# A change to a kernel

A Trainium2 kernel in Tile. Each change is traced through the code before it is run; then its result is given, and at the end why.

## The inputs

The reference program's inputs, by name, type and shape:

~~~text
x: float32 [1250, 512]
src: int32 [41250]
dst: int32 [41250]
edge_attr_4: float32 [41250, 4]
edge_attr_8: float32 [41250, 8]
L0_gnn_W_up0: float32 [128, 128]
L0_gnn_W_up1: float32 [128, 128]
L0_gnn_W_mlp1: float32 [8, 64]
L0_gnn_W_mlp2: float32 [64, 64]
L0_gnn_W_mlp3: float32 [64, 64]
L0_gnn_W_mlp4: float32 [64, 512]
L0_gnn_W_out0: float32 [256, 128]
L0_gnn_W_out1: float32 [256, 128]
L0_mix_Wq: float32 [512, 512]
L0_mix_bq: float32 [512]
L0_mix_Wk: float32 [512, 512]
L0_mix_bk: float32 [512]
L0_mix_Wv: float32 [512, 512]
L0_mix_bv: float32 [512]
L0_mix_Wl: float32 [512, 512]
L0_mix_bl: float32 [512]
L0_ffn_ln_g: float32 [512]
L0_ffn_ln_b: float32 [512]
L0_ffn_w_r: float32 [8, 512]
L0_ffn_b_r: float32 [8]
L0_ffn_W1: float32 [8, 512, 2048]
L0_ffn_b1: float32 [8, 2048]
L0_ffn_W2: float32 [8, 2048, 512]
L0_ffn_b2: float32 [8, 512]
L1_gnn_W1: float32 [512, 1024]
L1_gnn_b1: float32 [1024]
L1_gnn_W2: float32 [1024, 512]
L1_gnn_b2: float32 [512]
L1_mix_w_qkv: float32 [512, 1536]
L1_mix_w_out: float32 [512, 512]
L1_mix_b_out: float32 [512]
L1_mix_ln_scale: float32 [512]
L1_ffn_router_w: float32 [11, 512]
L1_ffn_W1: float32 [6, 512, 341]
L1_ffn_b1: float32 [6, 341]
L1_ffn_W2: float32 [6, 341, 512]
L1_ffn_b2: float32 [6, 512]
~~~

## The kernel

This version passes the check below. Parts that the changes do not touch are left out, as marked.

~~~python
import math
from contextlib import ExitStack
import numpy as np
import concourse.bass as bass
import concourse.tile as tile
from concourse import mybir
from concourse._compat import with_exitstack
F32 = mybir.dt.float32
I32 = mybir.dt.int32
AF = mybir.ActivationFunctionType
OP = mybir.AluOpType
AX = mybir.AxisListType
PSUM = bass.MemoryType.PSUM
DRAM = bass.MemoryType.DRAM
N = 1250
D = 512
P = 128
R = 125
NT = N // R
CH = [(0, 500), (500, 1000), (1000, 1250)]
NE = 41250
ET = -(-NE // P)
GT = 8
EG = -(-ET // GT)
HID = 64
NTAB = 2
AP_ = 1280
A_TRASH = N * AP_
SILU_2MOM = 1.679177
EPS = 1e-5
E0, F0 = 8, 2048
E1, F1 = 6, 341
NP1 = 11
PARTS = [(6,), (5, 1), (4, 2), (4, 1, 1), (3, 3), (3, 2, 1), (3, 1, 1, 1), (2, 2, 2), (2, 2, 1, 1),
         (2, 1, 1, 1, 1), (1, 1, 1, 1, 1, 1)]
@with_exitstack
def tile_graph_layers(ctx: ExitStack, tc: tile.TileContext, i: dict, out: bass.AP):
    nc = tc.nc
    V, S, T, G = nc.vector, nc.scalar, nc.tensor, nc.gpsimd
    def pool(stack, name, bufs=1, space=None):
        return stack.enter_context(tc.tile_pool(name=name, bufs=bufs, **({"space": space} if space else {})))
    dram = pool(ctx, "dram", space=DRAM)
    cst = pool(ctx, "cst")
    wp = pool(ctx, "w", bufs=4)
    psum = pool(ctx, "psum", space=PSUM)
    def mm_tile(name):
        return psum.tile([P, 512], F32, tag="mm", bufs=3, name=name)
    def in_tile(name):
        return psum.tile([P, 512], F32, tag="in", bufs=2, name=name)
    def tr_tile(name):
        return psum.tile([P, 512], F32, tag="tr", bufs=2, name=name)
    def row_bcast(dst, src):
        nc.sync.dma_start(dst, bass.AP(tensor=src.tensor, offset=src.offset, ap=[[0, dst.shape[0]], [1, src.shape[-1]]]))
    def load_w(src, kt=4, f=512):
        w = wp.tile([P, 4, 512], F32, tag="w", name="w")
        nc.sync.dma_start(w[:, :kt, :f], src.rearrange("(k p) f -> p k f", p=P))
        return w
    jp = cst.tile([P, P], I32, name="jp")
    G.iota(jp, pattern=[[1, P]], base=0, channel_multiplier=-1)
    ident = cst.tile([P, P], F32, name="ident")
    V.tensor_scalar(ident, jp, 0.0, None, op0=OP.is_equal)
    eps = cst.tile([P, 1], F32, name="eps")
    V.memset(eps, EPS)
    X = cst.tile([P, NT, D], F32, name="X")
    for t in range(NT):
        nc.sync.dma_start(X[:R, t, :], i["x"][t * R:(t + 1) * R, :])
    flip = [0]
    def evict(dst, src):
        flip[0] ^= 1
        if flip[0]:
            V.tensor_copy(dst, src)
        else:
            S.copy(dst, src)
    def norm_stats(sp, src, name):
        st = sp.tile([P, V.BN_STATS_DIM], F32, tag="bst", bufs=3, name=f"{name}s")
        V.bn_stats(st[:R], src)
        mv = sp.tile([P, V.BN_AGGR_DIM], F32, tag="bmv", bufs=3, name=f"{name}m")
        V.bn_aggr(mv[:R], st[:R])
        rs = sp.tile([P, 1], F32, tag="brs", bufs=3, name=f"{name}r")
        S.activation(rs[:R], mv[:R, 1:2], AF.Sqrt, bias=eps[:R], scale=1.0)
        V.reciprocal(rs[:R], rs[:R])
        return mv, rs
    def norm(sp, dst, src, name):
        mv, rs = norm_stats(sp, src, name)
        V.tensor_scalar(dst, src, mv[:R, 0:1], rs[:R], op0=OP.subtract, op1=OP.mult)
    def transposed(dst, src, t):
        ps = tr_tile("ptr")
        v = ps[:, :4 * R].rearrange("p (k r) -> p k r", k=4)
        for k in range(4):
            T.transpose(v[:, k, :], src[:, k * P:(k + 1) * P], ident[:R, :R])
        evict(dst[:, :, t * R:(t + 1) * R], v)
    xup = dram.tile([N, D], F32, name="xup")
    agg = [dram.tile([N + P, 1024], F32, name=f"agg{n}") for n in range(NTAB)]
    adj = [dram.tile([A_TRASH + P, 1], F32, name=f"adj{n}") for n in range(NTAB)]
    with ExitStack() as s0:
        ec = pool(s0, "ec")
        ew = pool(s0, "ew", bufs=2)
        zero = ec.tile([P, 512], F32, name="zero")
        V.memset(zero, 0.0)
        def clear(flat, n):
            v = flat.rearrange("(p f) -> p f", p=P)
            f = n // P
            for a in range(0, f, 512):
                b = min(f, a + 512)
                nc.sync.dma_start(v[:, a:b], zero[:, :b - a])
        for n in range(NTAB):
            clear(agg[n].rearrange("a b -> (a b)"), (N + P) * 1024)
            clear(adj[n].rearrange("a b -> (a b)"), A_TRASH + P)
        wu = ec.tile([P, 2, P], F32, name="wu")
        nc.sync.dma_start(wu[:, 0, :], i["L0_gnn_W_up0"])
        nc.sync.dma_start(wu[:, 1, :], i["L0_gnn_W_up1"])
        xT = ec.tile([P, 4, N], F32, name="xT")
        for t in range(NT):
            xn = ew.tile([P, D], F32, tag="xn", name="xn")
            norm(ew, xn[:R], X[:R, t, :], "n0")
            transposed(xT, xn[:R], t)
            ps = tr_tile("pu1")
            v = ps[:, :3 * R].rearrange("p (m r) -> p m r", m=3)
            vec = xn[:R, P:].rearrange("p (u m) -> p m u", m=3)
            for m in range(3):
                T.transpose(v[:, m, :], vec[:, m, :], ident[:R, :R])
            xu = ew.tile([P, 3, R], F32, tag="xu", name="xu")
            evict(xu, v)
            pu = mm_tile("pu")
            T.matmul(pu[:R, :P], xT[:, 0, t * R:(t + 1) * R], wu[:, 0, :], start=True, stop=True)
            for m in range(3):
                T.matmul(pu[:R, (m + 1) * P:(m + 2) * P], xu[:, m, :], wu[:, 1, :], start=True, stop=True)
            us = ew.tile([P, D], F32, tag="us", name="us")
            S.mul(us[:R], pu[:R], 1.0 / math.sqrt(P))
            nc.sync.dma_start(xup[t * R:(t + 1) * R, :], us[:R])
        srcc = ec.tile([P, ET], I32, name="srcc")
        nc.sync.dma_start(srcc, i["src_cols"])
        dstc = ec.tile([P, ET], I32, name="dstc")
        nc.sync.dma_start(dstc, i["dst_cols"])
        y4 = ec.tile([P, ET, 4], F32, name="y4")
        nc.sync.dma_start(y4, i["edge_attr_4"])
        w1b = ec.tile([16, P], F32, name="w1b")
        w2b = ec.tile([P, P], F32, name="w2b")
        w3b = ec.tile([P, P], F32, name="w3b")
        w4b = ec.tile([P, 512], F32, name="w4b")
        for w, k, n in ((w1b, 8, "L0_gnn_W_mlp1"), (w2b, HID, "L0_gnn_W_mlp2"), (w3b, HID, "L0_gnn_W_mlp3")):
            V.memset(w, 0.0)
            for h in range(2):
                nc.sync.dma_start(w[h * k:(h + 1) * k, h * HID:(h + 1) * HID], i[n])
        for h in range(2):
            nc.sync.dma_start(w4b[h * HID:(h + 1) * HID, :], i["L0_gnn_W_mlp4"])
        tri = ec.tile([P, P], F32, name="tri")
        V.tensor_scalar(tri, jp, 0.0, None, op0=OP.is_lt)
        pcol = ec.tile([P, 1], I32, name="pcol")
        G.iota(pcol, pattern=[[0, 1]], base=0, channel_multiplier=1)
        trash = ec.tile([P, 2], F32, name="trash")
        V.tensor_scalar(trash[:, 0:1], pcol, float(N), None, op0=OP.add)
        V.tensor_scalar(trash[:, 1:2], pcol, float(A_TRASH), None, op0=OP.add)
        dstf = ec.tile([P, ET], F32, name="dstf")
        V.tensor_copy(dstf, dstc)
        srcf = ec.tile([P, ET], F32, name="srcf")
        V.tensor_copy(srcf, srcc)
        key = ec.tile([P, ET], F32, name="key")
        V.scalar_tensor_tensor(key, srcf, float(AP_), dstf, op0=OP.mult, op1=OP.add)
        away = ec.tile([P, 2, ET], F32, name="away")
        V.tensor_scalar(away[:, 0, :], dstf, -1.0, trash[:, 0:1], op0=OP.mult, op1=OP.add)
        V.tensor_scalar(away[:, 1, :], key, -1.0, trash[:, 1:2], op0=OP.mult, op1=OP.add)
        def bcast_edges(name, g, n):
            r = ew.tile([P, GT * P], I32, tag=name, name=name)
            s = i[name]
            nc.sync.dma_start(r[:, :n * P], bass.AP(tensor=s.tensor, offset=s.offset + g * GT * P,
                                                    ap=[[0, P], [1, n * P]]))
            return r
        def settle(t, msg, mine, idx):
            sm = ew.tile([P, 2, 512], F32, tag="sm", bufs=3, name="sm")
            mf = msg.rearrange("p a u -> p (a u)")
            for a in range(2):
                pd = mm_tile("pd")
                T.matmul(pd, mine, mf[:, a * 512:(a + 1) * 512], start=True, stop=True)
                S.copy(sm[:, a, :], pd)
            G.indirect_dma_start(
                out=agg[t % NTAB][:, :], out_offset=bass.IndirectOffsetOnAxis(ap=idx, axis=0),
                in_=sm.rearrange("p a f -> p (a f)"), in_offset=None, compute_op=OP.add)
        before = None
        for g in range(EG):
            n = min(GT, ET - g * GT)
            g0 = g * GT
            ef = ew.tile([16, 512], F32, tag="ef", name="ef")
# ... lines 184 to 187 left out
            for w, c in ((w1b, 1.0 / math.sqrt(8.0)), (w2b, SILU_2MOM / 8.0), (w3b, SILU_2MOM / 8.0)):
                ph = tr_tile("ph")
                T.matmul(ph, w, h, start=True, stop=True)
                h = ew.tile([P, 512], F32, tag="h", bufs=4, name="h")
                S.activation(h, ph, AF.Silu, scale=c)
            same = ew.tile([P, GT, P], F32, tag="same", name="same")
            jnk = ew.tile([P, P], F32, tag="jnk", name="jnk")
            both = ew.tile([P, P], F32, tag="both", name="both")
            cnt = ew.tile([P, 3, GT], F32, tag="cnt", bufs=3, name="cnt")
# ... lines 197 to 205 left out
            mv = ew.tile([P, 2, GT], F32, tag="mv", name="mv")
            idx = ew.tile([P, 2, GT], I32, tag="idx", bufs=3, name="idx")
# ... lines 208 to 210 left out
            for j in range(n):
# ... lines 212 to 215 left out
                sg = ew.tile([P, D], F32, tag="sg", bufs=4, name="sg")
# ... lines 217 to 223 left out
                msg = ew.tile([P, 8, P], F32, tag="msg", bufs=2, name="msg")
                s1 = sg[:, P:].rearrange("p (m u) -> p m u", m=3)
                w_ = [pw[:, a * P:(a + 1) * P] for a in range(4)]
                tm = ew.tile([P, 2, P], F32, tag="tm", name="tm")
# ... lines 228 to 244 left out
        bkv = ec.tile([P, 3, D], F32, name="bkv")
        for a, b in enumerate(("L0_mix_bk", "L0_mix_bv", "L0_mix_bl")):
            row_bcast(bkv[:, a, :], i[b])
        bq = ec.tile([P, 4], F32, name="bq")
        nc.sync.dma_start(bq, i["L0_mix_bq"])
        kvp = psum.tile([P, 4, P], F32, tag="acc", name="kvp")
        for t in range(NT):
            kv = []
            for a, w in enumerate((wk, wv)):
# ... lines 254 to 256 left out
                ks = ew.tile([P, D], F32, tag=f"kv{a}", name=f"kv{a}")
# ... lines 258 to 263 left out
        kvb = ec.tile([P, 4, P], F32, name="kvb")
        V.memset(kvb, 0.0)
        for h in range(2):
            hs = slice(h * 64, (h + 1) * 64)
            V.tensor_scalar(kvb[hs, :, hs], kvp[hs, :, hs], 1.0 / math.sqrt(N), None, op0=OP.mult)
        for c0, c1 in CH:
            c = c1 - c0
            qT = ew.tile([P, 4, 500], F32, tag="qT", bufs=1, name="qT")
            oT = ew.tile([P, 4, 500], F32, tag="oT", bufs=1, name="oT")
            for f in range(4):
                pq = in_tile("pq")
                for k in range(4):
                    T.matmul(pq[:, :c], wq[:, k, f * P:(f + 1) * P], xT[:, k, c0:c1], start=k == 0, stop=k == 3)
                S.activation(qT[:, f, :c], pq[:, :c], AF.Identity, bias=bq[:, f:f + 1], scale=1.0)
                po = mm_tile("po")
                T.matmul(po[:, :c], kvb[:, f, :], qT[:, f, :c], start=True, stop=True)
                V.tensor_copy(oT[:, f, :c], po[:, :c])
            for t in range(c0 // R, c1 // R):
                r0 = t * R - c0
                py = mm_tile("py")
                for f in range(4):
                    T.matmul(py[:R], oT[:, f, r0:r0 + R], wl[:, f, :], start=f == 0, stop=f == 3)
                V.tensor_tensor(X[:R, t, :], py[:R], X[:R, t, :], op=OP.add)
    with ExitStack() as s0:
        oc = pool(s0, "oc")
        ow = pool(s0, "ow", bufs=2)
        wo = oc.tile([P, 2, 2, P], F32, name="wo")
        for a, b in enumerate(("L0_gnn_W_out0", "L0_gnn_W_out1")):
            nc.sync.dma_start(wo[:, a, :, :], i[b].rearrange("(k p) f -> p k f", p=P))
        cout = SILU_2MOM / 8.0 / 16.0 / 10.0
        for t in range(NT):
            ag = [ow.tile([P, 1024], F32, tag=f"ag{n}", name=f"ag{n}") for n in range(NTAB)]
            for n in range(NTAB):
                nc.sync.dma_start(ag[n][:R], agg[n][t * R:(t + 1) * R, :])
            for n in range(1, NTAB):
                V.tensor_tensor(ag[0][:R], ag[0][:R], ag[n][:R], op=OP.add)
            mT = ow.tile([P, 8, R], F32, tag="mT", name="mT")
            for a in range(2):
                ps = tr_tile("pm")
                v = ps[:, :4 * R].rearrange("p (k r) -> p k r", k=4)
                for k in range(4):
                    c = (4 * a + k) * P
                    T.transpose(v[:, k, :], ag[0][:R, c:c + P], ident[:R, :R])
                evict(mT[:, 4 * a:4 * a + 4, :], v)
            pz = mm_tile("pz")
            for o, w, blocks in ((0, 0, (0, 1)), (1, 1, (2, 5)), (2, 1, (3, 6)), (3, 1, (4, 7))):
                for k, b in enumerate(blocks):
                    T.matmul(pz[:R, o * P:(o + 1) * P], mT[:, b, :], wo[:, w, k, :], start=k == 0, stop=k == 1)
            V.scalar_tensor_tensor(X[:R, t, :P], pz[:R, :P], cout, X[:R, t, :P], op0=OP.mult, op1=OP.add)
            xv = X[:R, t, P:].rearrange("p (v m) -> p m v", m=3)
            V.scalar_tensor_tensor(xv, pz[:R, P:].rearrange("p (m v) -> p m v", m=3), cout, xv,
                                   op0=OP.mult, op1=OP.add)
    with ExitStack() as s1:
        xp = pool(s1, "xp")
        XN = xp.tile([P, NT, D], F32, name="XN")
        with ExitStack() as s2:
            ap = pool(s2, "adj")
            At = ap.tile([P, NT, N], F32, name="At")
            with ExitStack() as s3:
                fc = pool(s3, "fc")
                fw = pool(s3, "fw", bufs=2)
                lng = fc.tile([P, 2, D], F32, name="lng")
                row_bcast(lng[:, 0, :], i["L0_ffn_ln_g"])
                row_bcast(lng[:, 1, :], i["L0_ffn_ln_b"])
                wr = fc.tile([P, 4, E0], F32, name="wr")
                nc.sync.dma_start(wr, i["L0_ffn_w_r"].rearrange("(k p) e -> p k e", p=P))
                br = fc.tile([P, E0], F32, name="br")
                row_bcast(br, i["L0_ffn_b_r"])
                b1 = fc.tile([P, E0, 16], F32, name="b1")
                nc.sync.dma_start(b1, i["L0_ffn_b1"])
                b2 = fc.tile([E0, D], F32, name="b2")
                nc.sync.dma_start(b2, i["L0_ffn_b2"])
                hT = fc.tile([P, 4, N], F32, name="hT")
                lg = fc.tile([P, NT, E0], F32, name="lg")
                for t in range(NT):
                    u = fw.tile([P, D], F32, tag="u", name="u")
                    norm(fw, u[:R], X[:R, t, :], "n1")
                    hh = fw.tile([P, D], F32, tag="hh", name="hh")
                    norm(fw, hh[:R], u[:R], "n2")
                    V.tensor_tensor(hh[:R], hh[:R], lng[:R, 0, :], op=OP.mult)
                    V.tensor_tensor(hh[:R], hh[:R], lng[:R, 1, :], op=OP.add)
                    V.tensor_tensor(X[:R, t, :], X[:R, t, :], u[:R], op=OP.add)
                    transposed(hT, hh[:R], t)
                    pl = tr_tile("pl")
                    for k in range(4):
                        T.matmul(pl[:R, :E0], hT[:, k, t * R:(t + 1) * R], wr[:, k, :], start=k == 0, stop=k == 3)
                    V.tensor_tensor(lg[:R, t, :], pl[:R, :E0], br[:R], op=OP.add)
                gates = fc.tile([P, NT, E0], F32, name="gates")
                top2(nc, fc, lg[:R], gates[:R], R, NT, E0, softmax=True)
                for t in range(NT):
                    pg = tr_tile("pg")
                    T.transpose(pg[:E0, :R], gates[:R, t, :], ident[:R, :R])
                    gT = fw.tile([E0, R], F32, tag="gT", name="gT")
                    V.tensor_copy(gT, pg[:E0, :R])
                    pb = mm_tile("pb")
                    T.matmul(pb[:R], gT, b2, start=True, stop=True)
                    V.tensor_tensor(X[:R, t, :], pb[:R], X[:R, t, :], op=OP.add)
                for e in range(E0):
                    for q in range(4):
                        wa = load_w(i["L0_ffn_W1"][e, :, q * 512:(q + 1) * 512])
                        wb = load_w(i["L0_ffn_W2"][e, q * 512:(q + 1) * 512, :])
                        for c0, c1 in CH:
                            c = c1 - c0
                            hd = fw.tile([P, 4, 500], F32, tag="hd", bufs=3, name="hd")
                            for f in range(4):
                                ph = in_tile("phd")
                                for k in range(4):
                                    T.matmul(ph[:, :c], wa[:, k, f * P:(f + 1) * P], hT[:, k, c0:c1],
                                             start=k == 0, stop=k == 3)
                                S.activation(hd[:, f, :c], ph[:, :c], AF.Gelu,
                                             bias=b1[:, e, 4 * q + f:4 * q + f + 1], scale=1.0)
                            for t in range(c0 // R, c1 // R):
                                r0 = t * R - c0
                                py = mm_tile("pye")
                                for f in range(4):
                                    T.matmul(py[:R], hd[:, f, r0:r0 + R], wb[:, f, :], start=f == 0, stop=f == 3)
                                V.scalar_tensor_tensor(X[:R, t, :], py[:R], gates[:R, t, e:e + 1], X[:R, t, :],
                                                       op0=OP.mult, op1=OP.add)
            with ExitStack() as s3:
                gc = pool(s3, "gc")
                gw = pool(s3, "gw", bufs=2)
                ones = gc.tile([P, P], F32, name="ones")
                V.memset(ones, 1.0)
                av = [a[:A_TRASH, :].rearrange("(r c) o -> r (c o)", c=AP_) for a in adj]
                for s in range(NT):
                    nc.sync.dma_start(At[:R, s, :], av[0][s * R:(s + 1) * R, :N])
                    for n in range(1, NTAB):
                        for a in range(0, N, 625):
                            at = gw.tile([P, 625], F32, tag="at", name="at")
                            nc.sync.dma_start(at[:R], av[n][s * R:(s + 1) * R, a:a + 625])
                            V.tensor_tensor(At[:R, s, a:a + 625], At[:R, s, a:a + 625], at[:R], op=OP.add)
                    V.tensor_tensor(At[:R, s, s * R:(s + 1) * R], At[:R, s, s * R:(s + 1) * R], ident[:R, :R], op=OP.add)
                dr = gc.tile([P, N], F32, name="dr")
                for c0, c1 in CH:
                    pdg = in_tile("pdg")
                    for s in range(NT):
                        T.matmul(pdg[:, :c1 - c0], ones[:R, :], At[:R, s, c0:c1], start=s == 0, stop=s == NT - 1)
                    S.activation(dr[:, c0:c1], pdg[:, :c1 - c0], AF.Sqrt)
                V.reciprocal(dr, dr)
                dc = gc.tile([P, NT], F32, name="dc")
                for s in range(NT):
                    jk = gw.tile([P, R], F32, tag="jk", name="jk")
                    V.scalar_tensor_tensor(jk[:R], dr[:R, s * R:(s + 1) * R], 1.0, ident[:R, :R],
                                           op0=OP.mult, op1=OP.mult, accum_out=dc[:R, s:s + 1])
                    V.scalar_tensor_tensor(At[:R, s, :], At[:R, s, :], dc[:R, s:s + 1], dr[:R], op0=OP.mult, op1=OP.mult)
                for t in range(NT):
                    norm(gw, XN[:R, t, :], X[:R, t, :], "n3")
                g1 = [load_w(i["L1_gnn_W1"][:, a * 512:(a + 1) * 512]) for a in range(2)]
                g2 = [load_w(i["L1_gnn_W2"][a * 512:(a + 1) * 512, :]) for a in range(2)]
                gb1 = gc.tile([P, 8], F32, name="gb1")
                nc.sync.dma_start(gb1, i["L1_gnn_b1"])
                gb2 = gc.tile([P, D], F32, name="gb2")
                row_bcast(gb2, i["L1_gnn_b2"])
                pr = gc.tile([P, NT, D], F32, name="pr")
                for c0, c1 in CH:
                    c = c1 - c0
                    gT = gw.tile([P, 4, 500], F32, tag="hd", bufs=4, name="ggT")
                    for k in range(4):
                        pg = in_tile("pgc")
                        for s in range(NT):
                            T.matmul(pg[:, :c], XN[:R, s, k * P:(k + 1) * P], At[:R, s, c0:c1],
                                     start=s == 0, stop=s == NT - 1)
                        evict(gT[:, k, :c], pg[:, :c])
                    hd = [gw.tile([P, 4, 500], F32, tag="hd", bufs=4, name="ghd") for _ in range(2)]
                    for f in range(8):
                        ph = in_tile("pgh")
                        for k in range(4):
                            T.matmul(ph[:, :c], g1[f // 4][:, k, (f % 4) * P:(f % 4 + 1) * P], gT[:, k, :c],
                                     start=k == 0, stop=k == 3)
                        S.activation(hd[f // 4][:, f % 4, :c], ph[:, :c], AF.Relu, bias=gb1[:, f:f + 1], scale=1.0)
# ... lines 434 to 440 left out
                for t in range(NT):
# ... lines 442 to 444 left out
                    z = gw.tile([P, D], F32, tag="z", name="z")
                    V.tensor_tensor(z[:R], pz[:R], gb2[:R], op=OP.add)
                    V.scalar_tensor_tensor(X[:R, t, :], z[:R], 0.0, X[:R, t, :], op0=OP.max, op1=OP.add)
        with ExitStack() as s2:
            mc = pool(s2, "mc")
            mw = pool(s2, "mw", bufs=2)
            xT = mc.tile([P, 4, N], F32, name="xT1")
# ... lines 452 to 455 left out
            bo = mc.tile([P, 2, D], F32, name="bo")
            row_bcast(bo[:, 0, :], i["L1_mix_b_out"])
            row_bcast(bo[:, 1, :], i["L1_mix_ln_scale"])
            kT = mc.tile([P, 4, N], F32, name="kT")
            kst = mc.tile([P, 3, 4], F32, name="kst")
# ... lines 461 to 471 left out
            qT = mc.tile([P, 4, N], F32, name="qT1")
            kvp = psum.tile([P, 4, P], F32, tag="acc", name="kvp1")
            for t in range(NT):
# ... lines 475 to 477 left out
                ek = mw.tile([P, D], F32, tag="ek", name="ek")
# ... lines 479 to 482 left out
                vs = mw.tile([P, D], F32, tag="vs", name="vs")
# ... lines 484 to 490 left out
                qs = mw.tile([P, 8, 64], F32, tag="qs", name="qs")
                qm = mw.tile([P, 3, 8], F32, tag="qm", name="qm")
# ... lines 493 to 500 left out
            kvb = mc.tile([P, 4, P], F32, name="kvb1")
# ... lines 502 to 507 left out
            for c0, c1 in CH:
                c = c1 - c0
                oT = mw.tile([P, 4, 500], F32, tag="oT", name="oT1")
# ... lines 511 to 514 left out
                for t in range(c0 // R, c1 // R):
# ... lines 516 to 519 left out
                    ys = mw.tile([P, D], F32, tag="ys", bufs=3, name="ys")
# ... lines 521 to 524 left out
    with ExitStack() as s1:
        fc = pool(s1, "fc1")
        fw = pool(s1, "fw1", bufs=2)
        uT = fc.tile([P, 4, N], F32, name="uT")
        for t in range(NT):
            u = fw.tile([P, D], F32, tag="u", name="u1")
            norm(fw, u[:R], X[:R, t, :], "n5")
            transposed(uT, u[:R], t)
        rw = fc.tile([P, 4, NP1], F32, name="rw")
        nc.sync.dma_start(rw, i["L1_ffn_router_w"].rearrange("(k p) e -> p k e", p=P))
        b1 = fc.tile([P, E1, 3], F32, name="b1f")
        nc.sync.dma_start(b1, i["L1_ffn_b1"])
        mean = fc.tile([P, 4], F32, name="mean")
        V.tensor_reduce(mean, uT, AX.X, OP.add)
        mb = fc.tile([P, 4, P], F32, name="mb")
        V.tensor_scalar(mb, mean[:, :, None].to_broadcast([P, 4, P]), 1.0 / N, None, op0=OP.mult)
        pl = tr_tile("plr")
        for k in range(4):
            T.matmul(pl[:, :NP1], mb[:, k, :], rw[:, k, :], start=k == 0, stop=k == 3)
        pb = fc.tile([P, 1, NP1], F32, name="pb")
        sm = fc.tile([P, 3], F32, name="smr")
# ... lines 546 to 549 left out
        sel = fc.tile([P, 1, NP1], F32, name="sel")
        top2(nc, fc, pb, sel, P, 1, NP1, softmax=False)
        pw = fc.tile([P, E1, NP1], F32, name="pwt")
# ... lines 553 to 556 left out
        V.tensor_tensor(pw, pw, sel.to_broadcast([P, E1, NP1]), op=OP.mult)
        ew_ = fc.tile([P, 2, E1], F32, name="ewt")
        V.tensor_reduce(ew_[:, 0, :], pw, AX.X, OP.add)
        V.scalar_tensor_tensor(ew_[:, 1, :], ew_[:, 0, :], 1e-6, ew_[:, 0, :], op0=OP.is_gt, op1=OP.mult)
        FK = [(0, 128), (128, 256), (256, F1)]
        for e in range(E1):
            wa = load_w(i["L1_ffn_W1"][e], f=F1)
            wb = wp.tile([P, 4, 512], F32, tag="w", name="wb")
            nc.sync.dma_start(wb[:, :2, :], i["L1_ffn_W2"][e, :256, :].rearrange("(k p) f -> p k f", p=P))
            nc.sync.dma_start(wb[:F1 + 1 - 256, 2, :], i["L1_ffn_W2"][e, 256:, :])
            for c0, c1 in CH:
                c = c1 - c0
                hd = fw.tile([P, 3, 500], F32, tag="hd", bufs=3, name="hd1")
                G.memset(hd[64:, 2, :c], 1.0)
                for f, (f0, f1) in enumerate(FK):
                    ph = in_tile("ph1")
                    for k in range(4):
                        T.matmul(ph[:f1 - f0, :c], wa[:, k, f0:f1], uT[:, k, c0:c1], start=k == 0, stop=k == 3)
                    S.activation(hd[:f1 - f0, f, :c], ph[:f1 - f0, :c], AF.Gelu, bias=b1[:f1 - f0, e, f:f + 1], scale=1.0)
                for t in range(c0 // R, c1 // R):
                    r0 = t * R - c0
                    py = mm_tile("pyf")
                    for f, kk in enumerate((P, P, F1 + 1 - 256)):
                        T.matmul(py[:R], hd[:kk, f, r0:r0 + R], wb[:kk, f, :], start=f == 0, stop=f == 2)
                    V.scalar_tensor_tensor(X[:R, t, :], py[:R], ew_[:R, 1, e:e + 1], X[:R, t, :],
                                           op0=OP.mult, op1=OP.add)
        for t in range(NT):
            nc.sync.dma_start(out[t * R:(t + 1) * R, :], X[:R, t, :])
def top2(nc, sp, x, dst, r, a, e, softmax):
    V = nc.vector
    q = [P, a, e]
    iota = sp.tile([P, e], F32, name=f"iota{e}")
    nc.gpsimd.iota(iota, pattern=[[1, e]], base=64, channel_multiplier=0, allow_small_or_imprecise_dtypes=True)
    ib = iota[:r, None, :].to_broadcast([r, a, e])
    m = sp.tile([P, 6, a], F32, name=f"m{e}")
    oh = [sp.tile(q, F32, name=f"oh{n}_{e}") for n in range(2)]
    cand = sp.tile(q, F32, name=f"cand{e}")
    rest = sp.tile(q, F32, name=f"rest{e}")
    def wide(c):
        return m[:r, c, :, None].to_broadcast([r, a, e])
    cur = x
    for n in range(2):
        V.tensor_reduce(m[:r, n, :], cur, AX.X, OP.max)
        V.tensor_tensor(cand[:r], cur, wide(n), op=OP.is_equal)
        V.scalar_tensor_tensor(cand[:r], cand[:r], -64.0, ib, op0=OP.mult, op1=OP.add)
        V.tensor_reduce(m[:r, 2, :], cand[:r], AX.X, OP.min)
        V.tensor_tensor(oh[n][:r], cand[:r], wide(2), op=OP.is_equal)
        if n == 0:
            V.scalar_tensor_tensor(rest[:r], oh[0][:r], -3.0e38, cur, op0=OP.mult, op1=OP.add)
            cur = rest[:r]
    if softmax:
        V.tensor_tensor(m[:r, 3, :], m[:r, 1, :], m[:r, 0, :], op=OP.subtract)
        nc.scalar.activation(m[:r, 3, :], m[:r, 3, :], AF.Exp)
        V.tensor_scalar(m[:r, 4, :], m[:r, 3, :], 1.0, None, op0=OP.add)
        V.reciprocal(m[:r, 4, :], m[:r, 4, :])
        V.tensor_tensor(m[:r, 5, :], m[:r, 3, :], m[:r, 4, :], op=OP.mult)
    else:
        V.tensor_tensor(m[:r, 3, :], m[:r, 0, :], m[:r, 1, :], op=OP.add)
        V.reciprocal(m[:r, 3, :], m[:r, 3, :])
        V.tensor_tensor(m[:r, 4, :], m[:r, 0, :], m[:r, 3, :], op=OP.mult)
        V.tensor_tensor(m[:r, 5, :], m[:r, 1, :], m[:r, 3, :], op=OP.mult)
    V.tensor_tensor(oh[0][:r], oh[0][:r], wide(4), op=OP.mult)
    V.tensor_tensor(oh[1][:r], oh[1][:r], wide(5), op=OP.mult)
    V.tensor_tensor(dst, oh[0][:r], oh[1][:r], op=OP.add)
def _padded(a, rows, fill=0):
    full = np.full((rows, *a.shape[1:]), fill, a.dtype)
    full[:a.shape[0]] = a
    return full
def _over_partitions(b, tiles):
    full = np.zeros((*b.shape[:-1], tiles * P), b.dtype)
    full[..., :b.shape[-1]] = b
    return np.moveaxis(full.reshape(*b.shape[:-1], tiles, P), -1, 0)
def _layout(v):
    a = {k: np.asarray(x) for k, x in v.items()}
    src = _padded(a.pop("src"), ET * P)
    dst = _padded(a.pop("dst"), ET * P, N)
    a["src_row"], a["dst_row"] = src, dst
    a["src_cols"], a["dst_cols"] = src.reshape(ET, P).T, dst.reshape(ET, P).T
    a["edge_attr_4"] = _padded(a["edge_attr_4"], ET * P).reshape(ET, P, 4).transpose(1, 0, 2)
    e8 = _padded(a["edge_attr_8"], EG * GT * P).reshape(EG, 2, 512, 8)
    a["edge_attr_8"] = e8.transpose(1, 3, 0, 2).reshape(16, EG, 512)
    for k in ("L0_mix_Wq", "L0_mix_Wk", "L0_mix_Wv", "L0_mix_Wl", "L0_ffn_w_r", "L1_ffn_router_w"):
        a[k] = a[k].T
    a["L0_mix_bq"] = _over_partitions(a["L0_mix_bq"], 4)
    a["L0_ffn_b1"] = _over_partitions(a["L0_ffn_b1"], 16)
    a["L1_gnn_b1"] = _over_partitions(a["L1_gnn_b1"], 8)
    a["L1_ffn_b1"] = _over_partitions(a["L1_ffn_b1"], 3)
    a["L1_ffn_W2"] = np.concatenate([a["L1_ffn_W2"], a.pop("L1_ffn_b2")[:, None, :]], axis=1)
    return {k: np.ascontiguousarray(x) for k, x in a.items()}
def kernel(**inputs):
    import concourse.bacc as _bacc
    from concourse.bass_utils import run_bass_kernel_spmd as _run
    nc = _bacc.Bacc("TRN2", target_bir_lowering=False, num_devices=1)
    arrays, args = {}, {}
    for name, a in _layout(inputs).items():
        arrays[f"in_{name}"] = a
        args[name] = nc.dram_tensor(f"in_{name}", a.shape, mybir.dt.from_np(a.dtype), kind="ExternalInput").ap()
    out = nc.dram_tensor("out", (N, D), F32, kind="ExternalOutput").ap()
    with tile.TileContext(nc) as tc:
        tile_graph_layers(tc, args, out)
    return _run(nc, [arrays], core_ids=[0]).results[0]["out"]
~~~

## The check

Each version is built for the chip and then run in the instruction-level simulator with its race detector on. The run must end, and the outputs must be finite and agree with the reference within bounds. A version can fail by a data race, a semaphore race, a deadlock, NaN or inf, wrong values, a read of memory that it has not written, or a refusal by the build. The simulator fills memory that was never written with NaN and refuses most reads of bytes that still belong to an earlier tile. Tile gives a tile its slot at its first write; tiles of one tag take their slots in the order in which the code first writes them, while other ready work may be reordered; a deadlock over slots is found when the kernel is built. The race detector takes semaphore waits and drains, with what follows from them, as order. Queue order serves between TensorE's matmuls and transposes, except in the row-tile case below; on another engine it does not order a compute instruction's write after an earlier compute instruction's read, whatever the distance. It also counts as data races, when nothing orders them, two engines on one PSUM bank and 32-partition quadrant, reads included; two matmuls from different row tiles of one tiling mode into one bank and quadrant; and two Pool instructions in which different Q7 cores both read or both write the same 16 partitions, the cores being counted from each operand's start partition. A wait on an engine's compute instruction covers its earlier compute instructions. Most reads of SBUF or PSUM bytes last written under another tensor's name are refused, padding included.

## Change 1, to the kernel above

~~~diff
--- before.py
+++ after.py
@@ -29,6 +29,9 @@
 SILU_2MOM = 1.679177
 EPS = 1e-5
 E0, F0 = 8, 2048
+UT = 2 * P
+NU = (2 * N - E0) // UT + E0
+NU0 = -(-2 * N // UT)
 E1, F1 = 6, 341
 NP1 = 11
 PARTS = [(6,), (5, 1), (4, 2), (4, 1, 1), (3, 3), (3, 2, 1), (3, 1, 1, 1), (2, 2, 2), (2, 2, 1, 1),
@@ -313,72 +316,193 @@
             xv = X[:R, t, P:].rearrange("p (v m) -> p m v", m=3)
             V.scalar_tensor_tensor(xv, pz[:R, P:].rearrange("p (m v) -> p m v", m=3), cout, xv,
                                    op0=OP.mult, op1=OP.add)
+    hrow = dram.tile([N, D], F32, name="hrow")
+    yrow = dram.tile([NU * UT, D], F32, name="yrow")
+    with ExitStack() as s3:
+        fc = pool(s3, "fc")
+        fw = pool(s3, "fw", bufs=2)
+        lng = fc.tile([P, 2, D], F32, name="lng")
+        row_bcast(lng[:, 0, :], i["L0_ffn_ln_g"])
+        row_bcast(lng[:, 1, :], i["L0_ffn_ln_b"])
+        wr = fc.tile([P, 4, E0], F32, name="wr")
+        nc.sync.dma_start(wr, i["L0_ffn_w_r"].rearrange("(k p) e -> p k e", p=P))
+        br = fc.tile([P, E0], F32, name="br")
+        row_bcast(br, i["L0_ffn_b_r"])
+        b2 = fc.tile([E0, D], F32, name="b2")
+        nc.sync.dma_start(b2, i["L0_ffn_b2"])
+        lg = fc.tile([P, NT, E0], F32, name="lg")
+        for t in range(NT):
+            u = fw.tile([P, D], F32, tag="u", name="u")
+            norm(fw, u[:R], X[:R, t, :], "n1")
+            hh = fw.tile([P, D], F32, tag="hh", name="hh")
+            norm(fw, hh[:R], u[:R], "n2")
+            V.tensor_tensor(hh[:R], hh[:R], lng[:R, 0, :], op=OP.mult)
+            V.tensor_tensor(hh[:R], hh[:R], lng[:R, 1, :], op=OP.add)
+            nc.sync.dma_start(hrow[t * R:(t + 1) * R, :], hh[:R])
+            V.tensor_tensor(X[:R, t, :], X[:R, t, :], u[:R], op=OP.add)
+            hT = fw.tile([P, 4, R], F32, tag="hT", name="hT")
+            transposed(hT, hh[:R], 0)
+            pl = tr_tile("pl")
+            for k in range(4):
+                T.matmul(pl[:R, :E0], hT[:, k, :], wr[:, k, :], start=k == 0, stop=k == 3)
+            V.tensor_tensor(lg[:R, t, :], pl[:R, :E0], br[:R], op=OP.add)
+        gates = fc.tile([P, NT, E0], F32, name="gates")
+        oh, gw2 = top2(nc, fc, lg[:R], gates[:R], R, NT, E0, softmax=True)
+        ones = fc.tile([P, P], F32, name="ones0")
+        V.memset(ones, 1.0)
+        trl = fc.tile([P, P], F32, name="trl")
+        V.tensor_scalar(trl, jp, 0.0, None, op0=OP.is_gt)
+        mk = fc.tile([P, NT + 1, E0], F32, name="mk")
+        V.tensor_tensor(mk[:R, :NT, :], oh[0][:R], oh[1][:R], op=OP.add)
+        cm = fc.tile([P, NT + 1, E0], F32, name="cm")
+        V.memset(cm[:, 0, :], 0.0)
+        for t in range(NT):
+            V.tensor_tensor(cm[:R, t + 1, :], cm[:R, t, :], mk[:R, t, :], op=OP.add)
+        V.memset(mk[:, NT, :], 0.0)
+        pp_ = tr_tile("ppos")
+        pv_ = pp_[:, :(NT + 1) * E0]
+        T.matmul(pv_, trl[:R, :], mk[:R].rearrange("p t e -> p (t e)"), start=True, stop=False)
+        T.matmul(pv_, ones[:R, :], cm[:R].rearrange("p t e -> p (t e)"), start=False, stop=True)
+        pos = fc.tile([P, NT + 1, E0], F32, name="pos")
+        V.tensor_copy(pos, pv_.rearrange("p (t e) -> p t e", e=E0))
+        KU = -(-N // UT)
+        stp = fc.tile([P, KU], F32, name="stp")
+        G.iota(stp, pattern=[[UT, KU]], base=0, channel_multiplier=0, allow_small_or_imprecise_dtypes=True)
+        cmp_ = fc.tile([P, E0, KU], F32, name="cmpu")
+        V.tensor_tensor(cmp_, pos[:, NT, :, None].to_broadcast([P, E0, KU]), stp[:, None, :].to_broadcast([P, E0, KU]),
+                        op=OP.is_gt)
+        un = fc.tile([P, 3, E0], F32, name="un")
+        V.tensor_reduce(un[:, 0, :], cmp_, AX.X, OP.add)
+        V.tensor_copy(un[:, 1, :], un[:, 0, :])
+        for e in range(1, E0):
+            V.tensor_tensor(un[:, 1, e:e + 1], un[:, 1, e - 1:e], un[:, 0, e:e + 1], op=OP.add)
+        V.tensor_tensor(un[:, 2, :], un[:, 1, :], un[:, 0, :], op=OP.subtract)
+        ui = fc.tile([P, NU], F32, name="ui")
+        G.iota(ui, pattern=[[1, NU]], base=0, channel_multiplier=0, allow_small_or_imprecise_dtypes=True)
+        cme = fc.tile([P, NU, E0], F32, name="cme")
+        V.tensor_tensor(cme, ui[:, :, None].to_broadcast([P, NU, E0]), un[:, 1, None, :].to_broadcast([P, NU, E0]),
+                        op=OP.is_ge)
+        eu = fc.tile([P, 2, NU], F32, name="eu")
+        V.tensor_reduce(eu[:, 0, :], cme, AX.X, OP.add)
+        V.tensor_scalar(eu[:, 0, :], eu[:, 0, :], float(E0 - 1), None, op0=OP.min)
+        V.memset(eu[:, 1, 0:1], 1.0)
+        V.tensor_tensor(eu[:, 1, 1:], eu[:, 0, 1:], eu[:, 0, :NU - 1], op=OP.not_equal)
+        plan = fc.tile([P, 2 * NU + 1], I32, name="plan")
+        V.tensor_copy(plan[:, :2 * NU], eu.rearrange("p a u -> p (a u)"))
+        V.tensor_copy(plan[:, 2 * NU:], un[:, 1, E0 - 1:E0])
+        row = fc.tile([P, NT, E0], F32, name="row")
+        V.scalar_tensor_tensor(row[:R], un[:R, 2, None, :].to_broadcast([R, NT, E0]), float(UT), pos[:R, :NT, :],
+                               op0=OP.mult, op1=OP.add)
+        rw_ = fc.tile([P, 2, NT, E0], F32, name="rw_")
+        rf = fc.tile([P, 2, NT], F32, name="rf")
+        for n in range(2):
+            V.tensor_tensor(rw_[:R, n], oh[n][:R], row[:R], op=OP.mult)
+            V.tensor_reduce(rf[:R, n, :], rw_[:R, n], AX.X, OP.add)
+        ri = fc.tile([P, 2 * NT], I32, name="ri")
+        V.tensor_copy(ri[:R], rf[:R].rearrange("p n t -> p (n t)"))
+        NB = NU * UT // P
+        part = fc.tile([P, 2, 2 * NT], I32, name="part")
+        V.tensor_scalar(part[:R, 0, :], ri[:R], 7, None, op0=OP.arith_shift_right)
+        V.tensor_scalar(part[:R, 1, :], ri[:R], P - 1, None, op0=OP.bitwise_and)
+        pf = fc.tile([P, 2, 2 * NT], F32, name="pf")
+        V.tensor_copy(pf[:R], part[:R])
+        bi = fc.tile([P, P], F32, name="bi")
+        G.iota(bi, pattern=[[1, P]], base=0, channel_multiplier=0, allow_small_or_imprecise_dtypes=True)
+        ti = fc.tile([P, 2, NT], F32, name="ti")
+        G.iota(ti, pattern=[[0, 2], [R, NT]], base=0, channel_multiplier=1, allow_small_or_imprecise_dtypes=True)
+        hi = fc.tile([P, 2 * NT, NB], F32, name="hi")
+        q = [R, 2 * NT, NB]
+        V.tensor_tensor(hi[:R], bi[:R, None, :NB].to_broadcast(q), pf[:R, 0, :, None].to_broadcast(q), op=OP.is_equal)
+        V.tensor_tensor(hi[:R], hi[:R], ti[:R].rearrange("p n t -> p (n t)")[:, :, None].to_broadcast(q), op=OP.mult)
+        ps = mm_tile("pslot")
+        for a in range(2 * NT):
+            lo = fw.tile([P, P], F32, tag="lo", bufs=3, name="lo")
+            V.tensor_scalar(lo[:R], bi[:R], pf[:R, 1, a:a + 1], None, op0=OP.is_equal)
+            T.matmul(ps[:, :NB], lo[:R], hi[:R, a, :], start=a == 0, stop=a == 2 * NT - 1)
+        slot = fc.tile([P, NB], I32, name="slot")
+        V.tensor_copy(slot, ps[:, :NB])
+        for t in range(NT):
+            pg = tr_tile("pg")
+            T.transpose(pg[:E0, :R], gates[:R, t, :], ident[:R, :R])
+            gT = fw.tile([E0, R], F32, tag="gT", name="gT")
+            V.tensor_copy(gT, pg[:E0, :R])
+            pb = mm_tile("pb")
+            T.matmul(pb[:R], gT, b2, start=True, stop=True)
+            V.tensor_tensor(X[:R, t, :], pb[:R], X[:R, t, :], op=OP.add)
+        ew1 = [fc.tile([P, 4, 512], F32, name=f"ew1_{q}") for q in range(4)]
+        ew2 = [fc.tile([P, 4, 512], F32, name=f"ew2_{q}") for q in range(4)]
+        def value(n, engines, top):
+            return nc.values_load(plan[0:1, n:n + 1], engines=engines, min_val=0, max_val=top,
+                                  skip_runtime_bounds_check_because="worked out above, within these bounds")
+        SPE = (mybir.EngineType.SP,)
+        def arrive(u):
+            hu = fw.tile([P, 4, UT], F32, tag="hu", name="hu")
+            for a in range(2):
+                xu = fw.tile([P, D], F32, tag="xu", bufs=3, name="xu")
+                G.indirect_dma_start(
+                    out=xu, out_offset=None, in_=hrow[:, :],
+                    in_offset=bass.IndirectOffsetOnAxis(ap=slot[:, 2 * u + a:2 * u + a + 1], axis=0))
+                pt = tr_tile("phu")
+                for k in range(4):
+                    T.transpose(pt[:, k * P:(k + 1) * P], xu[:, k * P:(k + 1) * P], ident)
+                evict(hu[:, :, a * P:(a + 1) * P], pt.rearrange("p (k r) -> p k r", k=4))
+            return hu
+        def weights(u):
+            e, new = value(u, SPE, E0 - 1), value(NU + u, SPE, 1)
+            b1 = fw.tile([P, 16], F32, tag="b1", name="b1")
+            nc.sync.dma_start(b1[:, None, :], i["L0_ffn_b1"][:, bass.ds(e, 1), :])
+            for q in range(4):
+                nc.sync.dma_start(
+                    ew1[q], i["L0_ffn_W1"][bass.ds(e, 1), :, q * 512:(q + 1) * 512].rearrange("o (k p) f -> p (o k) f", p=P),
+                    cond=new)
+                nc.sync.dma_start(
+                    ew2[q], i["L0_ffn_W2"][bass.ds(e, 1), q * 512:(q + 1) * 512, :].rearrange("o (k p) f -> p (o k) f", p=P),
+                    cond=new)
+            return b1
+        def unit(u, hu):
+            b1 = weights(u)
+            hd = []
+            for q in range(4):
+                hd.append(fw.tile([P, 4, UT], F32, tag="hd", bufs=6, name="hd"))
+                for f in range(4):
+                    ph = in_tile("phd")
+                    for k in range(4):
+                        T.matmul(ph[:, :UT], ew1[q][:, k, f * P:(f + 1) * P], hu[:, k, :], start=k == 0, stop=k == 3)
+                    S.activation(hd[q][:, f, :], ph[:, :UT], AF.Gelu, bias=b1[:, 4 * q + f:4 * q + f + 1], scale=1.0)
+            after = arrive(u + 1) if u + 1 < NU else None
+            py = [mm_tile("pye") for _ in range(2)]
+            for q in range(4):
+                for f in range(4):
+                    for a in range(2):
+                        T.matmul(py[a], hd[q][:, f, a * P:(a + 1) * P], ew2[q][:, f, :],
+                                 start=q == 0 and f == 0, stop=q == 3 and f == 3)
+            for a in range(2):
+                yo = fw.tile([P, D], F32, tag="yo", bufs=3, name="yo")
+                evict(yo, py[a])
+                nc.scalar.dma_start(yrow[u * UT + a * P:u * UT + (a + 1) * P, :], yo)
+            return after
+        hu = arrive(0)
+        for u in range(NU0):
+            hu = unit(u, hu)
+        n_units = value(2 * NU, mybir.ALL_ENGINES, NU)
+        with ExitStack() as s4:
+            for u in range(NU0, NU):
+                s4.enter_context(tc.If(n_units > u))
+                hu = unit(u, hu)
+        for t in range(NT):
+            for n in range(2):
+                yg = fw.tile([P, D], F32, tag="yg", bufs=4, name="yg")
+                G.indirect_dma_start(
+                    out=yg[:R], out_offset=None, in_=yrow[:, :],
+                    in_offset=bass.IndirectOffsetOnAxis(ap=ri[:R, n * NT + t:n * NT + t + 1], axis=0))
+                V.scalar_tensor_tensor(X[:R, t, :], yg[:R], gw2[:R, 4 + n, t:t + 1], X[:R, t, :],
+                                       op0=OP.mult, op1=OP.add)
     with ExitStack() as s1:
         xp = pool(s1, "xp")
         XN = xp.tile([P, NT, D], F32, name="XN")
         with ExitStack() as s2:
             ap = pool(s2, "adj")
             At = ap.tile([P, NT, N], F32, name="At")
-            with ExitStack() as s3:
-                fc = pool(s3, "fc")
-                fw = pool(s3, "fw", bufs=2)
-                lng = fc.tile([P, 2, D], F32, name="lng")
-                row_bcast(lng[:, 0, :], i["L0_ffn_ln_g"])
-                row_bcast(lng[:, 1, :], i["L0_ffn_ln_b"])
-                wr = fc.tile([P, 4, E0], F32, name="wr")
-                nc.sync.dma_start(wr, i["L0_ffn_w_r"].rearrange("(k p) e -> p k e", p=P))
-                br = fc.tile([P, E0], F32, name="br")
-                row_bcast(br, i["L0_ffn_b_r"])
-                b1 = fc.tile([P, E0, 16], F32, name="b1")
-                nc.sync.dma_start(b1, i["L0_ffn_b1"])
-                b2 = fc.tile([E0, D], F32, name="b2")
-                nc.sync.dma_start(b2, i["L0_ffn_b2"])
-                hT = fc.tile([P, 4, N], F32, name="hT")
-                lg = fc.tile([P, NT, E0], F32, name="lg")
-                for t in range(NT):
-                    u = fw.tile([P, D], F32, tag="u", name="u")
-                    norm(fw, u[:R], X[:R, t, :], "n1")
-                    hh = fw.tile([P, D], F32, tag="hh", name="hh")
-                    norm(fw, hh[:R], u[:R], "n2")
-                    V.tensor_tensor(hh[:R], hh[:R], lng[:R, 0, :], op=OP.mult)
-                    V.tensor_tensor(hh[:R], hh[:R], lng[:R, 1, :], op=OP.add)
-                    V.tensor_tensor(X[:R, t, :], X[:R, t, :], u[:R], op=OP.add)
-                    transposed(hT, hh[:R], t)
-                    pl = tr_tile("pl")
-                    for k in range(4):
-                        T.matmul(pl[:R, :E0], hT[:, k, t * R:(t + 1) * R], wr[:, k, :], start=k == 0, stop=k == 3)
-                    V.tensor_tensor(lg[:R, t, :], pl[:R, :E0], br[:R], op=OP.add)
-                gates = fc.tile([P, NT, E0], F32, name="gates")
-                top2(nc, fc, lg[:R], gates[:R], R, NT, E0, softmax=True)
-                for t in range(NT):
-                    pg = tr_tile("pg")
-                    T.transpose(pg[:E0, :R], gates[:R, t, :], ident[:R, :R])
-                    gT = fw.tile([E0, R], F32, tag="gT", name="gT")
-                    V.tensor_copy(gT, pg[:E0, :R])
-                    pb = mm_tile("pb")
-                    T.matmul(pb[:R], gT, b2, start=True, stop=True)
-                    V.tensor_tensor(X[:R, t, :], pb[:R], X[:R, t, :], op=OP.add)
-                for e in range(E0):
-                    for q in range(4):
-                        wa = load_w(i["L0_ffn_W1"][e, :, q * 512:(q + 1) * 512])
-                        wb = load_w(i["L0_ffn_W2"][e, q * 512:(q + 1) * 512, :])
-                        for c0, c1 in CH:
-                            c = c1 - c0
-                            hd = fw.tile([P, 4, 500], F32, tag="hd", bufs=3, name="hd")
-                            for f in range(4):
-                                ph = in_tile("phd")
-                                for k in range(4):
-                                    T.matmul(ph[:, :c], wa[:, k, f * P:(f + 1) * P], hT[:, k, c0:c1],
-                                             start=k == 0, stop=k == 3)
-                                S.activation(hd[:, f, :c], ph[:, :c], AF.Gelu,
-                                             bias=b1[:, e, 4 * q + f:4 * q + f + 1], scale=1.0)
-                            for t in range(c0 // R, c1 // R):
-                                r0 = t * R - c0
-                                py = mm_tile("pye")
-                                for f in range(4):
-                                    T.matmul(py[:R], hd[:, f, r0:r0 + R], wb[:, f, :], start=f == 0, stop=f == 3)
-                                V.scalar_tensor_tensor(X[:R, t, :], py[:R], gates[:R, t, e:e + 1], X[:R, t, :],
-                                                       op0=OP.mult, op1=OP.add)
             with ExitStack() as s3:
                 gc = pool(s3, "gc")
                 gw = pool(s3, "gw", bufs=2)
@@ -615,9 +739,10 @@
         V.reciprocal(m[:r, 3, :], m[:r, 3, :])
         V.tensor_tensor(m[:r, 4, :], m[:r, 0, :], m[:r, 3, :], op=OP.mult)
         V.tensor_tensor(m[:r, 5, :], m[:r, 1, :], m[:r, 3, :], op=OP.mult)
-    V.tensor_tensor(oh[0][:r], oh[0][:r], wide(4), op=OP.mult)
-    V.tensor_tensor(oh[1][:r], oh[1][:r], wide(5), op=OP.mult)
-    V.tensor_tensor(dst, oh[0][:r], oh[1][:r], op=OP.add)
+    V.tensor_tensor(cand[:r], oh[0][:r], wide(4), op=OP.mult)
+    V.tensor_tensor(rest[:r], oh[1][:r], wide(5), op=OP.mult)
+    V.tensor_tensor(dst, cand[:r], rest[:r], op=OP.add)
+    return oh, m
 def _padded(a, rows, fill=0):
     full = np.full((rows, *a.shape[1:]), fill, a.dtype)
     full[:a.shape[0]] = a
~~~

### Trace

1. Hunks in order.
   - Constants: UT = 256, NU = (2500 − 8)//256 + 8 = 17, NU0 = ceil(2500/256) = 10.
   - The dense expert block under `At` is removed. A routed block is added before `XN`. It has DRAM tiles `hrow` [1250, 512] and `yrow` [4352, 512], pools `fc` and `fw`, a plan in SBUF, conditional weight loads, nested Ifs and a gather-back. PSUM tags used are tr, in and mm.
   - `top2`: the last products go to `cand` and `rest`, and `oh, m` are returned.

2. `top2` first. Does `V.tensor_tensor(cand[:r], oh[0][:r], wide(4), ...)` destroy a live value? `cand` was last read by the is_equal that makes `oh[1]`. `rest` was last read as `cur` in trip n = 1. Both are dead, so `oh` stays a pure one-hot. In the softmax branch m[4] is the first gate and m[5] the second, which matches `gw2[:R, 4 + n, t:t + 1]`. The L1 call has its own pool and ignores the return.

3. Positions. `jp` is column − partition, so `trl` is 1 where k < m. The first matmul (start=True, stop=False) counts earlier rows of the tile; the second adds `cm`, the totals of earlier tiles. Unwritten bytes? `mk[:R, :NT]` comes from the add and `mk[:, NT]` from a memset; `cm[:, 0]` is memset and trips t = 0..9 fill 1..10 on :R. Both matmuls read only :R. With M = 128 all output partitions are written, so `V.tensor_copy(pos, ...)` reads written PSUM. Column NT holds each expert's total on every partition. 88 columns fit one bank.

4. Units. KU = 5, thresholds 0, 256, ..., 1024, so the count above them is ceil(n_e/256) for n_e ≤ 1250. `un[:, 1]` is a running sum: trip e = 1 reads columns 0 and 1, trip 7 reads column 6. The total is at least 10 (2500/256 rounded up) and at most 17, so the ten unconditional units always exist and bounds 0..17 hold. `eu[:, 0]` counts ends ≤ u, skipping empty experts, and is clamped to 7. `eu[:, 1, 0:1]` is 1, so unit 0 always loads weights.

5. Rows and slots. `row` is first unit × 256 + pos, below 4352. Selecting by `oh[n]` gives one row per token and choice. `ri` is int32; shift by 7 gives a block 0..33 and the mask gives 0..127. The raw-bit rules make the AND exact; the page lists an arithmetic right shift as an ALU operation too. NB = 34. `hi[:R, a]` carries the token number in its block, `lo` selects the partition, and twenty matmuls a = 0..19 accumulate into `ps[:, :34]`, start only at a = 0. Each (partition, block) has at most one nonzero term, so values are tokens 0..1249; empty places give 0, a legal row of `hrow`. `slot` is written on all 128 partitions. `lo` has bufs=3 and each is released by its own matmul.

6. Gather sources. `hrow` is filled by ten sync DMAs covering 0..1249, before `arrive(0)` in code, and it is a Tile-tracked tile like `xup`. `xu` receives all 128 rows before four transposes with the full `ident`. `hu` is filled in both halves by `evict`. Each `pt` bank is read by one engine only.

7. Weights. `ew1[q]` and `ew2[q]` are loaded with `cond=new`. Could a skipped load leave wrong weights? For a middle unit, say u = 5 of the same expert as u = 4, new = 0 and the old bytes are that expert's. If it differs, new = 1. The If chain is consecutive, so no unit between is skipped. The source `o (k p) f -> p (o k) f` gives [128, 4, 512], as the tiles. `b1[:, None, :]` matches [P, 1, 16]. Loads run on sync, where plain copies without cast are legal. How a skipped DMA signals is builder behaviour that the Trainium skill does not say.

8. `unit` slots. Four `hd` per unit in six slots: unit 1's third `hd` waits for unit 0's first, released by the py matmuls that precede it. `hu` has two slots: `arrive(u + 1)` needs the slot of unit u − 1, already consumed. Two `py` of three mm banks, each its own accumulation group (16 matmuls each). Banks remain 3 + 2 + 2 + 1 = 8. No cycle appears.

9. Nested Ifs. `arrive(10)` is made by unit 9 outside; unit 10 runs only under n_units > 10, and its `arrive(11)` lies in that same block, inside which If 11 nests. So each `hu` read has its writer on the same path. Unit 16 makes none. Register demand of up to 34 SP values plus n_units is handled by automatic allocation; no printed line limits it.

10. Return. `yrow` rows of units not run stay unwritten. Does the gather read them? `ri` names only rows in units below n_units, all written by `nc.scalar.dma_start(yrow[...], yo)`. The `in_=yrow[:, :]` operand names all, but only indexed rows move. Each token gets two rows times its two gates; `b2` is added through `gates` as before. The sum equals the dense form, since other gates are zero.

11. Space per partition. X 20,480; jp, ident, eps about 1,030; wp 32,768. fc: lng 4,096, b2 2,048, ew 65,536, the rest about 10.5 KB with `hi` 2,720. fw: u 4,096, hh 4,096, hT 4,000, hu 8,192, xu 6,144, hd 24,576, yo 6,144, yg 8,192, lo 1,536, gT 1,000, small ones about 300. The total is close to 204,800 bytes against about 212,992 usable: some 8 KB spare, over the 5 KiB margin even with rounding of small tiles.

12. Operand rules. Pool touches only SBUF and DRAM. VectorE two-input operations all start at partition 0, so no quadrant mismatch. PSUM is one input at most. The removed block's waits went with its own tiles.

13. Weighing. No fault was found on any path. The riskiest new accesses are the conditional loads of `ew1`/`ew2`, closed by `V.memset(eu[:, 1, 0:1], 1.0)` with the consecutive not_equal, and the partial `yrow`, closed by `ri` staying below the units run. The residual doubt is the build of conditional DMAs and registers under nested Ifs. The forecast is a pass.

Verdict before the run: it passes the check (chance of passing: 75 in 100).

### Result

The version deadlocked.

~~~text
DeadlockException: Deadlock detected!
Tile hu_16321 (needed by I-16204, BassTileConditionalBlock from kernel.py::488) is waiting for a slot of tag 'hu' (without tag= or offset=, a tile's tag is its name) of pool 'fw' (bufs=2); all of that tag's slots are held by hu_15958, hu_16143.
If the tiles on a line above must be live at the same time, raise bufs= for their tag or give some of them another tag.
  line 780, in kernel: with tile.TileContext(nc) as tc:
~~~

## Trying a fix

The message names a conditional block, I-16204, whose `hu_16321` finds both `hu` slots held by `hu_15958` and `hu_16143`. `unit(u, hu)` calls `arrive(u + 1)`, so each `hu` is written in one scope and read inside the next `tc.If`. By the spacing of the numbers the three are likely `arrive(10)`, made outside; `arrive(11)`, under n_units > 10; and `arrive(12)`, under n_units > 11. A tile read in a nested block stays held in its own scope until that block ends, yet the nested block needs a third slot. Units 12 to 15 would repeat this. A repair must keep every `hu` within one scope. Raising bufs would need about eight slots of 4,096 bytes, beyond the spare space. So the prefetch stops at NU0, and each conditional unit gathers its own rows.

~~~diff
--- before.py
+++ after.py
@@ -470,5 +470,5 @@
                         T.matmul(ph[:, :UT], ew1[q][:, k, f * P:(f + 1) * P], hu[:, k, :], start=k == 0, stop=k == 3)
                     S.activation(hd[q][:, f, :], ph[:, :UT], AF.Gelu, bias=b1[:, 4 * q + f:4 * q + f + 1], scale=1.0)
-            after = arrive(u + 1) if u + 1 < NU else None
+            after = arrive(u + 1) if u + 1 < NU0 else None
             py = [mm_tile("pye") for _ in range(2)]
             for q in range(4):
@@ -489,5 +489,5 @@
             for u in range(NU0, NU):
                 s4.enter_context(tc.If(n_units > u))
-                hu = unit(u, hu)
+                unit(u, arrive(u))
         for t in range(NT):
             for n in range(2):
~~~

Each conditional `hu` is now written and read in one block, before the nested `If` opens, so its slot can return there as those of `hd`, `xu` and `yo` do. Unit 9 makes no `arrive(10)`. Every unit still gets exactly one gather, with the same slots and the same space. The remaining risk is a second fault behind the deadlock: the conditional weight DMAs, the register values under seven nested blocks, or the partly written `yrow`. A pass is more likely than not. Chance of passing: 72 in 100.

The patched version passed the check.

The pass confirms that ending the carry over `tc.If` breaks the cycle; it was not run on a chip. The patch cures the fault for the check, but gives up the early gather for units 10 to 16. "each `hu`" is false: `arrive(0)` to `arrive(9)` stay outside. "must keep" is too strong: buffers outside the rotation would serve. "about eight slots" is seven; "exactly one gather" is one `arrive`, two gathers.

## Why change 1 failed

A conditional block is ordered as one unit, so a tile from outside that it reads stays held until the whole block ends, nested levels included. The rule comes from how blocks are ordered, and the run bears it out. Before the change no rotating tile crossed a conditional block: the expert loops were plain Python loops, in which the last read frees a slot.

On a chip. The build stops while the instructions are being ordered, so no program exists and nothing reaches a chip.

The trace in hindsight. Step 8 went wrong: "`arrive(u + 1)` needs the slot of unit u − 1, already consumed." That holds for the flat loop, u = 0 to 9. For u = 11 the readers of that slot's tile sit in block 10, which still encloses block 11. The step did not ask whether that read's block had ended, and its "No cycle appears" is false for the same reason.

Step 9 came close. It noted "inside which If 11 nests", but used this only to show that every read has a writer. The printed `s4.enter_context(tc.If(n_units > u))` inside the loop, set beside `tag="hu"` in `fw` with `bufs=2`, showed the collision at the second nested level.

The `hd`, `b1`, `xu` and `yo` tiles are written and last read in one block before the next If opens, so their rotation does not share the fault. The patched version puts `hu` on the same footing.

To carry over. When a loop nests conditional blocks and hands a rotating tile from one level to the next, count that tag's slots on the basis that a tile written outside a block and read inside it stays held until the whole block, nested levels included, has ended.
